# A change to a kernel

A Trainium2 kernel in Tile for eight cores. Each change is traced through the code before it is run; then its result is given, and at the end why.

## The inputs

From the reference program:

~~~python
kernel_name = 'mk_conv_attn_hybrid_d2_conv_nhwc128_r4_942bb1'
~~~

The reference program's inputs, by name, type and shape, before any split over the cores:

~~~text
x: bfloat16 [16, 56, 56, 32]
L0_conv_norm1_g: bfloat16 [32]
L0_conv_norm1_b: bfloat16 [32]
L0_conv_qkv_w: bfloat16 [96, 32]
L0_conv_qkv_b: bfloat16 [96]
L0_conv_out_w: bfloat16 [32, 32]
L0_conv_out_b: bfloat16 [32]
L0_conv_pe_table: bfloat16 [4, 169]
L0_conv_norm2_g: bfloat16 [32]
L0_conv_norm2_b: bfloat16 [32]
L0_conv_mlp_w1: bfloat16 [128, 32]
L0_conv_mlp_b1: bfloat16 [128]
L0_conv_mlp_w2: bfloat16 [32, 128]
L0_conv_mlp_b2: bfloat16 [32]
L1_attn_Wq: bfloat16 [32, 32]
L1_attn_bq: bfloat16 [32]
L1_attn_Wk: bfloat16 [32, 32]
L1_attn_bk: bfloat16 [32]
L1_attn_Wv: bfloat16 [32, 32]
L1_attn_bv: bfloat16 [32]
L1_ffn_gate_w: bfloat16 [16, 32]
L1_ffn_gate_b: bfloat16 [16]
L1_ffn_weight1: bfloat16 [16, 33, 128]
L1_ffn_weight2: bfloat16 [16, 129, 32]
~~~

## The kernel

This version passes the check below.

~~~python
import numpy as np
import ml_dtypes
import concourse.bass as bass
from concourse import mybir
F = mybir.dt.float32
BF = mybir.dt.bfloat16
A = mybir.ActivationFunctionType
O = mybir.AluOpType
X = mybir.AxisListType.X
PSUM = bass.MemoryType.PSUM
NCORES = 8
GRP = [list(range(NCORES))]
def input_shard_spec():
    return {"x": (("core_a", "core_b", "hbm"), None, None, None)}
def _consts():
    cb = {}
    I32 = np.eye(32)
    C = I32 - 1.0 / 32
    cb["ident"] = np.eye(128)
    cb["cblk"] = np.kron(np.eye(4), C)
    cb["vblk"] = np.kron(np.eye(4), np.full((32, 32), 1.0 / 32))
    jr = np.zeros((128, 128))
    for k in range(49):
        jr[k, 48 - k] = 1
        jr[k, 64 + 48 - k] = 1
    jr[64:113] = jr[0:49]
    cb["jrev"] = jr
    om = np.zeros((128, 4, 64))
    for ab in range(2):
        for h in range(4):
            om[ab * 64 : ab * 64 + 49, h, ab * 32 + h * 8 : ab * 32 + h * 8 + 8] = 1
    cb["onesm"] = om.reshape(128, 256)
    bd = np.zeros((128, 4, 32))
    for j in range(4):
        bd[32 * j : 32 * j + 32, j] = 1
    cb["bdmask"] = bd.reshape(128, 128)
    D = np.zeros((128, 32))
    D[:32] = I32
    D[31, :] = -1
    D[:32, 31] = 0
    cb["dmat"] = D
    onec = np.zeros((128, 1))
    onec[31::32] = 1
    cb["onecol"] = np.repeat(onec, 2, axis=1)
    sb = np.zeros((128, 2, 128))
    sb[8, 0] = 1
    sb[10, 1] = 1
    cb["selb"] = sb.reshape(128, 256)
    bd64 = np.zeros((128, 4, 32))
    for j in range(4):
        bd64[16 * j : 16 * j + 16, j] = 1
    cb["bd64"] = bd64.reshape(128, 128)
    cf = {}
    cf["ident"] = np.eye(128)
    cf["avg4"] = np.kron(np.ones((4, 4)) / 4, I32)
    mh = np.zeros((128, 4))
    for p in range(128):
        mh[p, (p % 32) // 8] = 1
    cf["maskh"] = mh
    mj = np.zeros((128, 4))
    for p in range(128):
        mj[p, p // 32] = 1
    cf["maskj"] = mj
    lm = np.zeros((128, 128))
    lm[16:64, :] = -1e30
    lm[0:16, 64:128] = -1e30
    cf["lmask"] = lm
    se = np.zeros((128, 64))
    se[:64] = np.kron(np.ones((4, 4)), np.eye(16))
    cf["sele"] = se
    j8 = np.zeros((128, 4, 8))
    for j in range(4):
        j8[16 * j : 16 * j + 16, j] = 1
    cf["jm8"] = j8.reshape(128, 32)
    return cb, cf
def _pack(d):
    off, o, arrs = {}, 0, []
    for k, v in d.items():
        off[k] = (o, v.shape[1])
        o += v.shape[1]
        arrs.append(v)
    return np.concatenate(arrs, axis=1), off
class K:
    pass
def load_consts(tc, ins, pool, k, _):
    nc = tc.nc
    cb, cf = _consts()
    cbv, cbo = _pack(cb)
    cfv, cfo = _pack(cf)
    cbd = nc.inline_tensor(np.ascontiguousarray(cbv).astype(ml_dtypes.bfloat16), name="cpack_b")
    cfd = nc.inline_tensor(np.ascontiguousarray(cfv).astype(np.float32), name="cpack_f")
    cbt = pool.tile([128, cbv.shape[1]], BF, name="cbt")
    cft = pool.tile([128, cfv.shape[1]], F, name="cft")
    nc.scalar.dma_start(out=cbt[:], in_=cbd[:, :])
    k.xr0 = load_x(tc, ins, pool, 0)
    nc.scalar.dma_start(out=cft[:], in_=cfd[:, :])
    k.b = {n: cbt[:, o : o + w] for n, (o, w) in cbo.items()}
    k.f = {n: cft[:, o : o + w] for n, (o, w) in cfo.items()}
    vr = pool.tile([11, 32], BF, name="vr")
    vr128 = pool.tile([12, 128], BF, name="vr128")
    P = "L0_conv_"
    def row(eng, dst, name, n=32):
        eng.dma_start(out=dst, in_=ins[name][:].rearrange("(a b) -> a b", b=n))
    def load(shape, src, name, eng=nc.scalar):
        t = pool.tile(shape, BF, name=name)
        eng.dma_start(out=t[:], in_=src)
        return t
    row(nc.sync, vr[0:1, :], P + "norm1_g")
    row(nc.sync, vr[1:2, :], P + "norm1_b")
    row(nc.sync, vr[2:5, :], P + "qkv_b")
    row(nc.sync, vr[6:7, :], P + "norm2_g")
    row(nc.sync, vr[5:6, :], P + "out_b")
    row(nc.gpsimd, vr[7:8, :], P + "norm2_b")
    row(nc.gpsimd, vr128[11:12, :], P + "mlp_b1", 128)
    row(nc.gpsimd, vr[8:9, :], P + "mlp_b2")
    row(nc.gpsimd, vr[9:10, :], "L1_attn_bq")
    row(nc.gpsimd, vr[10:11, :], "L1_attn_bv")
    qkvw = load([96, 32], ins[P + "qkv_w"][:, :], "qkvw")
    wo = load([32, 32], ins[P + "out_w"][:, :], "wo")
    w1 = load([128, 32], ins[P + "mlp_w1"][:, :], "w1")
    w2 = load([32, 128], ins[P + "mlp_w2"][:, :], "w2", nc.sync)
    tb = pool.tile([113, 4, 91], BF, name="tb")
    tab = ins[P + "pe_table"]
    for a in range(7):
        src = bass.AP(tab.tensor if hasattr(tab, "tensor") else tab, a, [[13, 7], [169, 4], [1, 85]])
        for o, eng in ((0, nc.sync), (64, nc.scalar)):
            eng.dma_start(out=tb[o + a * 7 : o + a * 7 + 7, :, 0:85], in_=src)
    def later():
        k.raw["aq"] = load([32, 32], ins["L1_attn_Wq"][:, :], "aq", nc.sync)
        k.raw["ak"] = load([32, 32], ins["L1_attn_Wk"][:, :], "ak", nc.sync)
        k.raw["av"] = load([32, 32], ins["L1_attn_Wv"][:, :], "av", nc.sync)
        k.raw["gw"] = load([16, 32], ins["L1_ffn_gate_w"][:, :], "gw", nc.sync)
        k.w1e = load([33, 16, 128], ins["L1_ffn_weight1"][:, :, :].rearrange("e d h -> d e h"), "w1e", nc.sync)
        k.w2e = load([128, 16, 32], ins["L1_ffn_weight2"][:, 0:128, :].rearrange("e h o -> h e o"), "w2e", nc.sync)
        b2e = pool.tile([64, 32], BF, name="b2e")
        for j in range(4):
            nc.sync.dma_start(out=b2e[16 * j : 16 * j + 16, :], in_=ins["L1_ffn_weight2"][:, 128, :])
        k.b2e = b2e
    k.later = later
    k.eps5 = pool.tile([128, 1], F, name="eps5")
    nc.vector.memset(k.eps5[:], 1e-5)
    k.mhalf = pool.tile([128, 16], F, name="mhalf")
    nc.vector.memset(k.mhalf[:], -0.5)
    k.raw = dict(vr=vr, vr128=vr128, qkvw=qkvw, wo=wo, w1=w1, w2=w2, tb=tb)
    return k
def setup(tc, ins, k, pool, ps):
    nc = tc.nc
    vr, vr128, qkvw, wo, w1, w2, tb = (k.raw[n] for n in ("vr", "vr128", "qkvw", "wo", "w1", "w2", "tb"))
    V = nc.vector
    T = nc.tensor
    idb = k.b["ident"]
    bdm = k.b["bdmask"].rearrange("p (j c) -> p j c", j=4)
    def rep4(t, rows, n):
        r = pool.tile([rows, 4, n], BF, name=f"rep{rep4.i}")
        rep4.i += 1
        V.tensor_copy(r[:], t.unsqueeze(1).to_broadcast([rows, 4, n]))
        return r
    rep4.i = 0
    V.tensor_copy(vr128[0:11, :].rearrange("p (j c) -> p j c", j=4), vr[:, :].unsqueeze(1).to_broadcast([11, 4, 32]))
    pt = ps.tile([128, 1024], BF, name="wps", tag="b")
    T.transpose(pt[:, 0:12], vr128[:, :], idb[0:12, 0:12])
    vc = pool.tile([128, 12], F, name="vc")
    vcb = pool.tile([128, 12], BF, name="vcb")
    V.tensor_copy(vc[:], pt[:, 0:12])
    V.tensor_copy(vcb[:], pt[:, 0:12])
    k.vc = vc
    qw4 = rep4(qkvw[:], 96, 32)
    yield
    pt = ps.tile([128, 1024], BF, name="wps", tag="b")
    T.transpose(pt[:, 0:96], qw4[:].rearrange("p j c -> p (j c)"), idb[0:96, 0:96])
    wraw = pool.tile([128, 96], BF, name="wraw")
    wg = pool.tile([128, 96], BF, name="wg")
    V.tensor_copy(wraw[:], pt[:, 0:96])
    V.tensor_scalar(wg[:], pt[:, 0:96], vc[:, 0:1], None, op0=O.mult)
    sq8 = float(1.0 / np.sqrt(8.0))
    def blockdiag(src, name, scale=1.0, dt=BF):
        t = pool.tile([128, 4, 32], dt, name=name)
        V.scalar_tensor_tensor(t[:], src.unsqueeze(1).to_broadcast([128, 4, 32]), scale, bdm, op0=O.mult, op1=O.mult)
        return t[:].rearrange("p j c -> p (j c)")
    k.bdq = blockdiag(wg[:, 0:32], "bdq", sq8)
    k.bdk = blockdiag(wg[:, 32:64], "bdk")
    k.bdv = blockdiag(wg[:, 64:96], "bdv")
    def bc4(ap, n):
        r = rep4(ap, 32, n)
        return r[:].rearrange("p j c -> p (j c)")
    yield
    pf = ps.tile([128, 512], F, name="wpf", tag="b")
    T.matmul(pf[:, 0:1], bc4(wraw[0:32, 0:32], 32), vcb[0:32, 1:2], start=True, stop=True)
    k.biasq = pool.tile([128, 1], F, name="biasq")
    V.tensor_scalar(k.biasq[:], pf[:, 0:1], vc[:, 2:3], sq8, op0=O.add, op1=O.mult)
    yield
    pf = ps.tile([128, 512], F, name="wpf", tag="b")
    T.matmul(pf[0:32, 0:1], wraw[0:32, 64:96], vcb[0:32, 1:2], start=True, stop=True)
    bvt = pool.tile([32, 1], BF, name="bvt")
    V.tensor_scalar(bvt[:], pf[0:32, 0:1], vc[0:32, 4:5], None, op0=O.add)
    yield
    pf = ps.tile([128, 512], F, name="wpf", tag="b")
    T.matmul(pf[:, 0:32], bc4(wo[:, :], 32), k.b["cblk"][0:32, 0:32], start=True, stop=True)
    k.bdo = blockdiag(pf[:, 0:32], "bdo")
    cwo = pool.tile([32, 32], BF, name="cwo")
    V.tensor_copy(cwo[:], pf[0:32, 0:32])
    yield
    pf = ps.tile([128, 512], F, name="wpf", tag="b")
    T.matmul(pf[:, 0:1], bc4(cwo[:, :], 32), bvt[:, :], start=True, stop=False)
    T.matmul(pf[:, 0:1], bc4(k.b["cblk"][0:32, 0:32], 32), vcb[0:32, 5:6], start=False, stop=True)
    k.biaso = pool.tile([128, 1], F, name="biaso")
    V.tensor_copy(k.biaso[:], pf[:, 0:1])
    k.bt = pool.tile([113, 4, 7, 7], BF, name="bt")
    for o in (0, 64):
        V.tensor_copy(k.bt[o : o + 49], tb[o : o + 49].rearrange("p h (r t) -> p h t r", t=13)[:, :, 0:7, :])
    w14 = rep4(w1[:], 128, 32)
    yield
    pt = ps.tile([128, 1024], BF, name="wps", tag="b")
    T.transpose(pt[:, 0:128], w14[:].rearrange("p j c -> p (j c)"), idb)
    w1r = pool.tile([32, 128], BF, name="w1r")
    k.w1g = pool.tile([128, 128], BF, name="w1g")
    V.tensor_copy(w1r[:], pt[0:32, 0:128])
    V.tensor_scalar(k.w1g[:], pt[:, 0:128], vc[:, 6:7], None, op0=O.mult)
    yield
    pf = ps.tile([128, 512], F, name="wpf", tag="b")
    T.matmul(pf[:, 0:1], w1r[:], vcb[0:32, 7:8], start=True, stop=True)
    k.biasm = pool.tile([128, 1], F, name="biasm")
    V.tensor_scalar(k.biasm[:], pf[:, 0:1], vc[:, 11:12], None, op0=O.add)
    yield
    pt = ps.tile([128, 1024], BF, name="wps", tag="b")
    T.transpose(pt[:, 0:32], w2[:], idb[0:32, 0:32])
    aq, ak, av, gw = (k.raw[n] for n in ("aq", "ak", "av", "gw"))
    T.transpose(pt[0:32, 128:160], aq[:], idb[0:32, 0:32])
    T.transpose(pt[0:32, 256:288], ak[:], idb[0:32, 0:32])
    k.w2t = pool.tile([128, 32], BF, name="w2t")
    V.tensor_copy(k.w2t[:], pt[:, 0:32])
    aqt = pool.tile([32, 32], BF, name="aqt")
    akt = pool.tile([32, 32], BF, name="akt")
    V.tensor_copy(aqt[:], pt[0:32, 128:160])
    V.tensor_copy(akt[:], pt[0:32, 256:288])
    s32 = float(1.0 / np.sqrt(32.0))
    yield
    pf = ps.tile([128, 512], F, name="wpf", tag="b")
    akt4 = bc4(akt[:, :], 32)
    T.matmul(pf[:, 0:128], bc4(aqt[:, :], 32), akt4, start=True, stop=True)
    k.a4m = pool.tile([128, 4, 128], BF, name="a4m")
    for j in range(4):
        V.tensor_scalar(k.a4m[:, j, :], pf[:, 0:128], k.f["maskj"][:, j : j + 1], s32, op0=O.mult, op1=O.mult)
    yield
    pf = ps.tile([128, 512], F, name="wpf", tag="b")
    T.matmul(pf[:, 0:1], akt4, vcb[0:32, 9:10], start=True, stop=True)
    k.u = pool.tile([128, 1], F, name="ucol")
    V.tensor_scalar(k.u[:], pf[:, 0:1], s32, None, op0=O.mult)
    yield
    pf = ps.tile([128, 512], F, name="wpf", tag="b")
    T.matmul(pf[:, 0:32], bc4(k.b["dmat"][0:32, :], 32), av[:, :], start=True, stop=True)
    k.w33 = pool.tile([128, 33], BF, name="w33")
    V.tensor_copy(k.w33[:, 0:32], pf[:, 0:32])
    V.tensor_copy(k.w33[:, 32:33], k.b["onecol"][:, 0:1])
    yield
    pf = ps.tile([128, 512], F, name="wpf", tag="b")
    selb = k.b["selb"].rearrange("p (s m) -> p s m", s=2)
    T.matmul(pf[:, 0:32], selb[0:11, 0, :], vr[:, :], start=True, stop=True)
    T.matmul(pf[:, 64:96], selb[0:11, 1, :], vr[:, :], start=True, stop=True)
    k.b2bc = pool.tile([128, 32], F, name="b2bc")
    k.bvbc = pool.tile([128, 32], F, name="bvbc")
    V.tensor_copy(k.b2bc[:], pf[:, 0:32])
    V.tensor_copy(k.bvbc[:], pf[:, 64:96])
    gw4 = rep4(gw[:], 16, 32)
    yield
    pt = ps.tile([128, 1024], BF, name="wps", tag="b")
    T.transpose(pt[:, 0:16], gw4[:].rearrange("p j c -> p (j c)"), idb[0:16, 0:16])
    k.bdg = pool.tile([128, 4, 16], F, name="bdg")
    V.tensor_tensor(k.bdg[:], pt[:, 0:16].unsqueeze(1).to_broadcast([128, 4, 16]), bdm[:, :, 0:16], op=O.mult)
def load_x(tc, ins, pool, img):
    nc = tc.nc
    x = ins["x"]
    xr = pool.tile([112, 28, 32], BF, name=f"xr{img}")
    n = 0
    for c in range(2):
        for half in range(2):
            p0 = c * 56 + half * 28
            cols = [(0, 28, 25)] if half else [(3, 28, 0), (0, 3, 53)]
            rows = [(0, 28, 25)] if c else [(3, 28, 0), (0, 3, 53)]
            for r0, r1, sr in rows:
                for n0, n1, scol in cols:
                    n += 1
                    eng = nc.scalar if img == 0 and n % 2 else nc.sync
                    eng.dma_start(
                        out=xr[p0 + r0 : p0 + r1, n0:n1, :],
                        in_=x[img, sr : sr + r1 - r0, scol : scol + n1 - n0, :],
                    )
    return xr
def load_xu(tc, ins, pool, img):
    nc = tc.nc
    x = ins["x"]
    xu = pool.tile([128, 25, 32], BF, name=f"xu{img}")
    flat = x[img, :, :, :].rearrange("r w c -> (r w) c")
    nc.gpsimd.memset(xu[:, 24, :], 0.0)
    for c in range(2):
        nc.sync.dma_start(out=xu[:, 12 * c : 12 * c + 12, :], in_=flat[1536 * c : 1536 * c + 1536, :].rearrange("(p n) c -> p n c", n=12))
    nc.sync.dma_start(out=xu[0:64, 24, :], in_=flat[3072:3136, :])
    return xu
def together(*gens):
    gens = list(gens)
    while gens:
        for g in list(gens):
            if next(g, gens) is gens:
                gens.remove(g)
        yield
class Stage0:
    def __init__(self, tc, k, st, w, ps, img, vm, xr, xu):
        self.__dict__.update(tc=tc, k=k, st=st, w=w, ps=ps, img=img, vm=vm, xr=xr, xu=xu)
        self.act = img == 0
    def bank(self, name, tag=None, dt=F, n=512):
        return self.ps.tile([128, n], dt, name=name, tag=tag or self.k.tag)
    def copy(self, out, in_):
        nc = self.tc.nc
        nc.scalar.copy(out, in_) if self.act else nc.vector.tensor_copy(out, in_)
    def gn(self):
        nc, k, w = self.tc.nc, self.k, self.w0
        V, S, T, G = nc.vector, nc.scalar, nc.tensor, nc.gpsimd
        idb = k.b["ident"]
        xp = w.tile([112, 7, 4, 32], BF, name="xp", bufs=2)
        V.tensor_copy(xp[:], self.xr[:].rearrange("p (j t) c -> p t j c", j=4))
        yield
        xt_ps = self.bank("xt_ps", dt=BF, n=1024)
        for t in range(7):
            T.transpose(xt_ps[:, 112 * t : 112 * t + 112], xp[:, t, :, :].rearrange("p j c -> p (j c)"), idb[0:112, 0:112])
        stats = w.tile([128, 2, 6], F, name="stats", bufs=2)
        for s in range(2):
            V.bn_stats(stats[:, s, :], xt_ps[:, s * 392 : s * 392 + 392])
        self.xt = w.tile([128, 16, 7, 7], BF, name="xt", bufs=2)
        xv = xt_ps[:, 0:784].rearrange("p (t w r) -> p t w r", t=7, r=7)
        for c in range(2):
            self.copy(self.xt[:, 8 * c : 8 * c + 8].rearrange("p w t r -> p t w r"), xv[:, :, 8 * c : 8 * c + 8, :])
        mv = w.tile([128, 2], F, name="mv", bufs=2)
        V.bn_aggr(mv[:], stats[:])
        me = w.tile([128, 2], F, name="me", bufs=2)
        V.tensor_copy(me[:, 0:1], mv[:, 0:1])
        V.scalar_tensor_tensor(me[:, 1:2], mv[:, 0:1], mv[:, 0:1], mv[:, 1:2], op0=O.mult, op1=O.add)
        yield
        g_ps = self.bank("g_ps")
        T.matmul(g_ps[:, 0:2], k.f["avg4"], me[:], start=True, stop=True)
        gm = w.tile([128, 4], F, name="gm", bufs=2)
        V.tensor_copy(gm[:, 0:2], g_ps[:, 0:2])
        V.tensor_tensor(gm[:, 2:3], gm[:, 0:1], gm[:, 0:1], op=O.mult)
        V.tensor_tensor(gm[:, 3:4], gm[:, 1:2], gm[:, 2:3], op=O.subtract)
        gr = w.tile([128, 2], F, name="gr", bufs=2)
        S.activation(gr[:, 0:1], gm[:, 3:4], A.Ln, bias=k.eps5[:])
        S.activation(gr[:, 1:2], gr[:, 0:1], A.Exp, scale=-0.5)
        self.sc = w.tile([128, 128], BF, name="sc", bufs=2)
        V.tensor_scalar(self.sc[:], k.b["cblk"], gr[:, 1:2], None, op0=O.mult)
        nb = w.tile([128, 1], BF, name="nb", bufs=2)
        V.scalar_tensor_tensor(nb[:], gm[:, 0:1], -1.0, gr[:, 1:2], op0=O.mult, op1=O.mult)
        yield
        cb_ps = self.bank("cb_ps")
        T.matmul(cb_ps[:, 0:1], k.b["cblk"], nb[:], start=True, stop=True)
        self.cbias = w.tile([128, 1], F, name="cbias", bufs=2)
        V.tensor_copy(self.cbias[:], cb_ps[:, 0:1])
    def layernorm(self, zc, bias, out):
        nc, k, w = self.tc.nc, self.k, self.w0
        V, S, T, G = nc.vector, nc.scalar, nc.tensor, nc.gpsimd
        zs = w.tile([128, 392], BF, name="zs", bufs=4)
        sq = w.tile([128, 392], BF, name="sq", bufs=4)
        ln = w.tile([128, 392], F, name="ln", bufs=4)
        rs = w.tile([128, 392], BF, name="rs", bufs=4)
        if self.act:
            S.activation(sq[:], zc[:, 0:392], A.Square, bias=bias)
            V.tensor_scalar(zs[:], zc[:, 0:392], bias, None, op0=O.add)
        else:
            V.tensor_scalar(zs[:], zc[:, 0:392], bias, None, op0=O.add)
            V.tensor_tensor(sq[:], zs[:], zs[:], op=O.mult)
        yield
        vps = self.bank("var_ps")
        T.matmul(vps[:, 0:392], k.b["vblk"], sq[:], start=True, stop=True)
        S.activation(ln[:], vps[:, 0:392], A.Ln, bias=k.eps5[:])
        S.activation(rs[:], ln[:], A.Exp, scale=-0.5)
        V.tensor_tensor(out, zs[:], rs[:], op=O.mult)
    def window(self, c):
        nc, k, w, ps = self.tc.nc, self.k, self.w0, self.ps
        V, S, T, G = nc.vector, nc.scalar, nc.tensor, nc.gpsimd
        zc = self.bank("zc")
        T.matmul(zc[:, 0:392], self.sc[:], self.xt[:].rearrange("p w t r -> p (w t r)")[:, 392 * c : 392 * c + 392], start=True, stop=True)
        hn = w.tile([128, 408], BF, name="hn", bufs=4)
        G.memset(hn[:, 392:408], 0.0)
        yield from self.layernorm(zc, self.cbias[:], hn[:, 0:392])
        yield
        q_ps, k_ps = self.bank("q_ps"), self.bank("k_ps")
        T.matmul(q_ps[:, 0:392], k.bdq, hn[:, 0:392], start=True, stop=True)
        T.matmul(k_ps[:, 0:392], k.bdk, hn[:, 0:392], start=True, stop=True)
        qt = w.tile([128, 392], BF, name="qt", bufs=4)
        if self.act:
            S.activation(qt[:], q_ps[:, 0:392], A.Identity, bias=k.biasq[:])
        else:
            V.tensor_scalar(qt[:], q_ps[:, 0:392], k.biasq[:], None, op0=O.add)
        kt = w.tile([128, 408], BF, name="kt", bufs=4)
        G.memset(kt[:, 392:408], 0.0)
        V.tensor_copy(kt[:, 0:392], k_ps[:, 0:392])
        qbd = w.tile([128, 4, 392], BF, name="qbd", bufs=4)
        for h in range(4):
            V.tensor_scalar(qbd[:, h, :], qt[:], k.f["maskh"][:, h : h + 1], None, op0=O.mult)
        v_ps = self.bank("v_ps")
        for wi in range(8):
            ab, wp = wi % 2, wi // 2
            T.matmul(v_ps[64 * ab : 64 * ab + 64, wp * 128 : wp * 128 + 128], hn[:, wi * 49 : wi * 49 + 64], k.bdv, start=True, stop=True)
        vm = self.vm
        for ab in range(2):
            full = vm[64 * ab : 64 * ab + 49, :]
            dst = bass.AP(full.tensor, full.offset + c * 16 * 256 + ab * 32, [list(full.ap[0]), [256, 16], [72, 4], [1, 8]])
            src = v_ps[64 * ab : 64 * ab + 49, :].rearrange("p (w h d) -> p w h d", h=4, d=8)
            if ab:
                self.copy(dst, src)
            else:
                V.tensor_copy(dst, src)
        yield
        vmv = vm[:].rearrange("p (w h x) -> p w h x", h=4, x=64)
        onesm = k.b["onesm"].rearrange("p (h m) -> p h m", h=4)
        on = w.tile([128, 392], BF, name="on", bufs=4)
        def scores(i2):
            sp = [self.bank(f"sc{j}") for j in range(4)]
            for j in range(4):
                o = 64 * (j % 2)
                bt2 = k.bt[o : o + 49].rearrange("p h t r -> p (h t r)").unsqueeze(1).to_broadcast([49, 2, 196])
                T.matmul(sp[j][:, 0:392], k.b["jrev"][o : o + 49, :], bt2, start=True, stop=False, tile_position=(o, 0), skip_group_check=True)
            for hf in range(2):
                for j in range(4):
                    for ab in range(2):
                        wi = 4 * hf + 2 * i2 + ab
                        T.matmul(
                            sp[j][64 * ab : 64 * ab + 64, hf * 196 : hf * 196 + 196],
                            kt[32 * j : 32 * j + 32, wi * 49 : wi * 49 + 64],
                            qbd[32 * j : 32 * j + 32, :, wi * 49 : wi * 49 + 49],
                            start=False, stop=True, tile_position=(32 * j, 64 * ab), skip_group_check=True,
                        )
            p = w.tile([128, 4, 2, 4, 7, 7], BF, name="pw", bufs=3)
            for j in range(4):
                S.activation(p[:, j].rearrange("p f h t r -> p (f h t r)"), sp[j][:, 0:392], A.Exp)
            return p
        def pv(i2, p):
            oz = self.bank("oz", tag="oz")
            ov = oz[:, 0:196].rearrange("p (r j t) -> p j t r", r=7, j=4)
            zv = oz[:, 196:392].rearrange("p (r j t) -> p j t r", r=7, j=4)
            for j in range(4):
                for h in range(4):
                    for hf in range(2):
                        wp = c * 4 + hf * 2 + i2
                        T.matmul(ov[64 * hf : 64 * hf + 64, j, :, :], vmv[:, wp * 4 + j, h, :], p[:, j, hf, h, :, :],
                                 start=(h == 0), stop=(h == 3), tile_position=(0, 64 * hf), skip_group_check=True)
            for jp in range(2):
                for h in range(4):
                    for hf in range(2):
                        T.matmul(zv[64 * hf : 64 * hf + 64, 2 * jp : 2 * jp + 2, :, :], onesm[:, h, :], p[:, 2 * jp : 2 * jp + 2, hf, h, :, :],
                                 start=(h == 0), stop=(h == 3), tile_position=(0, 64 * hf), skip_group_check=True)
            lz = w.tile([128, 196], F, name="lz", bufs=4)
            rz = w.tile([128, 196], F, name="rz", bufs=4)
            S.activation(lz[:], oz[:, 196:392], A.Ln)
            S.activation(rz[:], lz[:], A.Exp, scale=-1.0)
            V.tensor_tensor(on[:, 196 * i2 : 196 * i2 + 196], oz[:, 0:196], rz[:], op=O.mult)
        p0 = scores(0)
        yield
        p1 = scores(1)
        yield
        pv(0, p0)
        yield
        pv(1, p1)
        yield
        oc = self.bank("oc")
        T.matmul(oc[:, 0:392], k.bdo, on[:], start=True, stop=True)
        h2 = w.tile([128, 392], BF, name="h2", bufs=4)
        yield from self.layernorm(oc, k.biaso[:], h2[:])
        yield
        if not hasattr(self, "gp"):
            self.gp = self.w.tile([128, 3136], BF, name="gp", bufs=2)
        gv = self.gp[:].rearrange("p (i ab r hf c) -> p i ab r hf c", i=4, ab=2, r=7, hf=2)
        for R in range(4):
            hf, ab = R // 2, R % 2
            m_ps = self.bank("m_ps")
            T.matmul(m_ps[:, 0:392], k.w1g[32 * R : 32 * R + 32, :], h2[32 * R : 32 * R + 32, :], start=True, stop=True, tile_position=(32 * R, 0))
            dst = gv[:, 2 * c : 2 * c + 2, ab, :, hf, :]
            src = m_ps[:, 0:392].rearrange("p (i r c) -> p i r c", i=2, r=7)
            if self.act and R % 2:
                S.activation(dst, src, A.Identity, bias=k.biasm[:])
            else:
                V.tensor_scalar(dst, src, k.biasm[:], None, op0=O.add)
            if R % 2:
                yield
    def gelu(self):
        nc, k, w = self.tc.nc, self.k, self.w
        S = nc.scalar
        self.g = w.tile([128, 3200], BF, name="g", bufs=2)
        nc.gpsimd.memset(self.g[:, 3136:3200], 0.0)
        if self.act:
            for c in range(2):
                ins = S.activation(self.g[:, 1568 * c : 1568 * c + 1568], self.gp[:, 1568 * c : 1568 * c + 1568], A.Gelu)
        else:
            ins = S.activation(self.g[:, 0:3136], self.gp[:], A.Gelu)
        with self.tc.issue_after(ins.ins):
            S.preload_act_table_set("natural_log_exp_and_others")
        st, img = self.st, self.img
        self.x1b = st.tile([128, 28, 32], BF, name=f"x1b{img}")
        nc.gpsimd.memset(self.x1b[:, 25:28, :], 0.0)
        self.x1v = st.tile([128, 25, 32], BF, name=f"x1v{img}")
        nc.gpsimd.memset(self.x1v[:, :, 31:32], 1.0)
        self.vh = st.tile([128, 32], BF, name=f"vh{img}")
        self.res = st.tile([128, 25, 32], F, name=f"res{img}")
        self.x1t = [st.tile([128, 3 + c, 128], BF, name=f"x1t{img}_{c}") for c in range(2)]
        self.gt = [st.tile([128, 4 if q < 6 else 1, 128], BF, name=f"gt{img}_{q}") for q in range(7)]
        self.xb = w.tile([128, 25, 32], F, name="xb", bufs=2)
        nc.gpsimd.tensor_tensor(self.xb[:], self.xu[:], k.b2bc[:].unsqueeze(1).to_broadcast([128, 25, 32]), op=O.add)
    def tokens(self, c):
        nc, k, w = self.tc.nc, self.k, self.w
        V, S, T, G = nc.vector, nc.scalar, nc.tensor, nc.gpsimd
        nn = 12 + c
        sl = slice(12 * c, 12 * c + nn)
        g = self.g
        y_ps = self.bank("y_ps")
        for i in range(nn):
            f0 = 1536 * c + i
            ga = g[:, f0 : f0 + 12 * 127 + 1 : 12] if i < 12 else g[:, 3072:3200]
            T.matmul(y_ps[:, i * 32 : i * 32 + 32], ga, k.w2t[:], start=True, stop=True)
        t = w.tile([128, 13, 32], F, name="t", bufs=2)[:, 0:nn, :]
        V.tensor_tensor(t, y_ps[:, 0 : nn * 32].rearrange("p (n c) -> p n c", c=32), self.xb[:, sl, :], op=O.add)
        yield
        sm = w.tile([128, 13], F, name="sm", bufs=2)[:, 0:nn]
        V.tensor_reduce(sm, t, axis=X, op=O.add)
        V.tensor_scalar(sm, sm, 1.0 / 32, None, op0=O.mult)
        tcn = w.tile([128, 13, 32], F, name="tcn", bufs=2)[:, 0:nn, :]
        V.tensor_tensor(tcn, t, sm.unsqueeze(2).to_broadcast([128, nn, 32]), op=O.subtract)
        sq = w.tile([128, 13, 32], F, name="tsq", bufs=2)[:, 0:nn, :]
        if self.act:
            S.activation(sq, tcn, A.Square)
        else:
            G.tensor_tensor(sq, tcn, tcn, op=O.mult)
        vv = w.tile([128, 13], F, name="vv", bufs=2)[:, 0:nn]
        V.tensor_reduce(vv, sq, axis=X, op=O.add)
        rt = w.tile([128, 13], F, name="rt", bufs=2)[:, 0:nn]
        if self.act:
            lt = w.tile([128, 13], F, name="lt", bufs=2)[:, 0:nn]
            S.activation(lt, vv, A.Ln, scale=1.0 / 32, bias=k.eps5[:])
            S.activation(rt, lt, A.Exp, scale=-0.5)
        else:
            V.tensor_scalar(vv, vv, 1.0 / 32, 1e-5, op0=O.mult, op1=O.add)
            G.tensor_tensor(rt, vv, k.mhalf[:, 0:nn], op=O.pow)
        rb = rt.unsqueeze(2).to_broadcast([128, nn, 32])
        V.tensor_tensor(self.x1b[:, sl, :], tcn, rb, op=O.mult)
        yield
        x1t = self.x1t[c]
        tp = self.bank("tp", dt=BF, n=1024)
        nq = 3 + c
        for i in range(nq):
            q = 3 * c + i
            T.transpose(tp[:, 128 * i : 128 * i + 128], self.x1b[:, 4 * q : 4 * q + 4, :].rearrange("p n c -> p (n c)"), k.b["ident"])
        self.copy(x1t[:], tp[:, 0 : 128 * nq].rearrange("p (q m) -> p q m", m=128))
        for i in range(nq):
            q = 3 * c + i
            n4 = 4 if q < 6 else 1
            gps = self.bank("gps")
            for jj in range(n4):
                T.matmul(gps[:, 128 * jj : 128 * jj + 128], k.a4m[:, jj, :], x1t[:, i, :], start=True, stop=True)
            yield
            V.tensor_scalar(self.gt[q][:], gps[:, 0 : 128 * n4].rearrange("p (n m) -> p n m", m=128), k.u[:], None, op0=O.add)
        G.tensor_copy(self.x1v[:, sl, 0:31], self.x1b[:, sl, 0:31])
        if c:
            V.tensor_copy(self.vh[0:64, :], self.x1v[0:64, 24, :])
            V.tensor_copy(self.vh[64:128, :], self.x1v[0:64, 24, :])
        x1 = w.tile([128, 13, 32], F, name="x1", bufs=1)[:, 0:nn, :]
        G.tensor_tensor(x1, tcn, rb, op=O.mult)
        G.tensor_tensor(x1, x1, k.bvbc[:].unsqueeze(1).to_broadcast([128, nn, 32]), op=O.add)
        G.tensor_tensor(self.res[:, sl, :], t, x1, op=O.add)
    def windows(self):
        yield from self.gn()
        yield from together(self.window(0), self.window(1))
    def after(self):
        self.gelu()
        yield
        yield from together(self.tokens(0), self.tokens(1))
    def ktile(self, n):
        jj, q = n % 4, n // 4
        return self.x1t[0 if q < 3 else 1][32 * jj : 32 * jj + 32, q if q < 3 else q - 3, :]
    def gcols(self, B, jj):
        return self.gt[B][32 * jj : 32 * jj + 32, :, :].rearrange("p n q -> p (n q)")
class Attn:
    def __init__(self, tc, k, st, w, ps, s0):
        self.__dict__.update(tc=tc, k=k, st=st, w=w, ps=ps, s0=s0, img=s0.img)
        img = self.img
        nc = tc.nc
        self.t2 = st.tile([128, 28, 32], F, name=f"t2_{img}")
        nc.gpsimd.memset(self.t2[:, 24:28, :], 0.0)
        self.x2b = w.tile([128, 28, 32], BF, name="x2b", bufs=2)
        self.L = w.tile([64, 896], F, name="L", bufs=2)
        self.cand = w.tile([64, 56], F, name="cand", bufs=2)
    def units(self):
        us = []
        for B in range(6):
            us += [(B, [[(n, 0, 512)] for n in range(3 * i, 3 * i + 3)]) for i in range(8)]
            if B % 2 == 0:
                us.insert(len(us) - 2, (B, None))
        bks = [[(4 * q + jj, 64 * q, 64) for q in range(6)] for jj in range(4)]
        us += [(6, bks[0:3]), (6, None), (6, bks[3:4])]
        return us
    def scores(self, B, bks):
        nc, k, w, ps, s0 = self.tc.nc, self.k, self.w, self.ps, self.s0
        S, T = nc.scalar, nc.tensor
        s = k.slots(ps)
        if bks is None:
            k24 = s0.x1t[1][0:32, 3, 0:64]
            ph = w.tile([128, 512], BF, name="ph", bufs=2)
            self.ph[B] = ph
            if B < 6:
                self.ph[B + 1] = ph
                for hb in range(2):
                    T.matmul(s[64 * hb : 64 * hb + 64, 0, :], k24, s0.gcols(B + hb, 0), start=True, stop=True,
                             tile_position=(0, 64 * hb), skip_group_check=True)
                S.activation(ph[:], s[:, 0, :], A.Exp)
            else:
                T.matmul(s[0:64, 0, 0:64], k24, s0.gcols(6, 0)[:, 0:64], start=True, stop=True, tile_position=(0, 0))
                S.activation(ph[0:64, 0:64], s[0:64, 0, 0:64], A.Exp)
            return None
        p = w.tile([128, 3, 512], BF, name="p", bufs=5)
        for b, bk in enumerate(bks):
            for n, c0, cn in bk:
                T.matmul(s[:, b, c0 : c0 + cn], s0.ktile(n), s0.gcols(B, n % 4)[:, 0:cn], start=True, stop=True, tile_position=(32 * (n % 4), 0))
        nb, cc = len(bks), bks[0][-1][1] + bks[0][-1][2]
        S.activation(p[:, 0:nb, 0:cc], s[:, 0:nb, 0:cc], A.Exp)
        return p
    def pv(self, B, bks, p, last):
        T = self.tc.nc.tensor
        s0 = self.s0
        nq = 512 if B < 6 else 64
        if B not in self.acc:
            self.acc[B] = self.ps.tile([128, 512], F, name="acc", tag="acc")
        acc = self.acc[B]
        for b, bk in enumerate(bks):
            for n, c0, cn in bk:
                cg = n % 4
                T.matmul(acc[32 * cg : 32 * cg + 32, 0:nq], s0.x1v[:, n, :], p[:, b, c0 : c0 + cn], start=(n < 4), stop=(n >= 21),
                         tile_position=(0, 32 * cg), skip_group_check=True)
        if last:
            hb = B % 2
            T.matmul(acc[0:32, 0:nq], s0.vh[64 * hb : 64 * hb + 64, :], self.ph[B][64 * hb : 64 * hb + 64, 0:nq], start=False, stop=True,
                     tile_position=(64 * hb, 0), skip_group_check=True)
    def stream(self):
        us = self.units()
        self.ph, self.acc, self.posts, self.lag = {}, {}, [], 4
        pend = []
        for i, (B, bks) in enumerate(us):
            p = self.scores(B, bks)
            if len(pend) == 2:
                self.retire(pend.pop(0))
            self.step_post()
            if p is not None:
                pend.append((B, bks, p, i + 1 == len(us) or us[i + 1][0] != B))
            yield
        self.lag = 1
        for u in pend:
            self.retire(u)
        while self.posts:
            self.step_post()
            yield
    def retire(self, pend):
        B, bks, p, last = pend
        self.pv(*pend)
        if last:
            self.posts.append(self.post(B))
            next(self.posts[-1])
    def step_post(self):
        if self.posts and next(self.posts[0], self) is self:
            self.posts.pop(0)
    def post(self, B):
        nc, k, w, ps, s0 = self.tc.nc, self.k, self.w, self.ps, self.s0
        V, S, T, G = nc.vector, nc.scalar, nc.tensor, nc.gpsimd
        nq = 512 if B < 6 else 64
        acc = self.acc[B]
        accs = w.tile([128, 512], BF, name="accs", bufs=2)
        V.tensor_copy(accs[:, 0:nq], acc[:, 0:nq])
        yield
        pjt = ps.tile([128, 512], F, name="pj", tag=k.tag)
        pj = pjt[:, 0:132].rearrange("p (n c) -> p n c", c=33)
        rc = w.tile([128, 4], F, name="rc", bufs=2)
        tm = w.tile([128, 4, 32], F, name="tm", bufs=2)
        t2, res = self.t2, s0.res
        if B < 6:
            for nn in range(4):
                T.matmul(pj[:, nn, :], accs[:, 128 * nn : 128 * nn + 128], k.w33[:], start=True, stop=True)
            V.reciprocal(rc[:], pj[:, :, 32])
            V.tensor_tensor(tm[:], pj[:, :, 0:32], rc[:].unsqueeze(2).to_broadcast([128, 4, 32]), op=O.mult)
            V.tensor_tensor(t2[:, 4 * B : 4 * B + 4, :], tm[:], res[:, 4 * B : 4 * B + 4, :], op=O.add)
        else:
            T.matmul(pj[0:64, 0, :], accs[:, 0:64], k.w33[:], start=True, stop=True)
            V.reciprocal(rc[0:64, 0:1], pj[0:64, 0, 32:33])
            V.scalar_tensor_tensor(t2[0:64, 24, :], pj[0:64, 0, 0:32], rc[0:64, 0:1], res[0:64, 24, :], op0=O.mult, op1=O.add)
        t = t2[:, 4 * B : 4 * B + 4, :]
        sm = w.tile([128, 4], F, name="asm", bufs=2)
        V.tensor_reduce(sm[:], t, axis=X, op=O.add)
        V.tensor_scalar(sm[:], sm[:], 1.0 / 32, None, op0=O.mult)
        tcn = w.tile([128, 4, 32], F, name="atcn", bufs=2)
        V.tensor_tensor(tcn[:], t, sm[:].unsqueeze(2).to_broadcast([128, 4, 32]), op=O.subtract)
        sq = w.tile([128, 4, 32], F, name="atsq", bufs=2)
        V.tensor_tensor(sq[:], tcn[:], tcn[:], op=O.mult)
        vv = w.tile([128, 4], F, name="avv", bufs=2)
        V.tensor_reduce(vv[:], sq[:], axis=X, op=O.add)
        V.tensor_scalar(vv[:], vv[:], 1.0 / 32, 1e-5, op0=O.mult, op1=O.add)
        rt = w.tile([128, 4], F, name="art", bufs=2)
        G.tensor_tensor(rt[:], vv[:], k.mhalf[:, 0:4], op=O.pow)
        x2 = w.tile([128, 4, 32], F, name="x2", bufs=2)
        V.tensor_tensor(x2[:], tcn[:], rt[:].unsqueeze(2).to_broadcast([128, 4, 32]), op=O.mult)
        G.tensor_copy(self.x2b[:, 4 * B : 4 * B + 4, :], x2[:])
        for _ in range(self.lag):
            yield
        tp = ps.tile([128, 512], F, name="tp2", tag=k.tag)
        T.transpose(tp[:, 0:128], x2[:].rearrange("p n c -> p (n c)"), k.f["ident"])
        x2t = w.tile([128, 128], F, name="x2t", bufs=2)
        V.tensor_copy(x2t[:], tp[:, 0:128])
        yield
        lp = ps.tile([128, 512], F, name="lp", tag=k.tag)
        T.matmul(lp[0:64, 0:128], k.bdg[:].rearrange("p j e -> p (j e)"), x2t[:], start=True, stop=True)
        Lb = self.L[:, 128 * B : 128 * B + 128]
        if B < 6:
            V.tensor_copy(Lb, lp[0:64, 0:128])
        else:
            V.tensor_tensor(Lb, lp[0:64, 0:128], k.f["lmask"][0:64, :], op=O.add)
        V.max(self.cand[:, 8 * B : 8 * B + 8], Lb)
    def experts(self):
        nc, k, w, ps, img = self.tc.nc, self.k, self.w, self.ps, self.img
        V, S, T, G = nc.vector, nc.scalar, nc.tensor, nc.gpsimd
        L, t2, x2b = self.L, self.t2, self.x2b
        def bank(name):
            return ps.tile([128, 512], F, name=name, tag=k.tag)
        cand = w.tile([64, 8], F, name="cand8", bufs=2)
        V.max(cand[:], self.cand[:])
        cx = w.tile([64, 4, 8], F, name="cx", bufs=2)
        V.tensor_tensor(cx[:], cand[:].unsqueeze(1).to_broadcast([64, 4, 8]), k.f["jm8"][0:64, :].rearrange("p (j m) -> p j m", j=4), op=O.mult)
        cps = bank("cps")
        T.matmul(cps[0:64, 0:32], k.f["sele"][0:64, :], cx[:].rearrange("p j m -> p (j m)"), start=True, stop=True)
        top = w.tile([64, 8], F, name="top", bufs=2)
        V.max(top[:], cps[0:64, 0:32])
        nmx = w.tile([64, 1], F, name="nmx", bufs=2)
        V.tensor_scalar(nmx[:], top[:, 0:1], -1.0, None, op0=O.mult)
        E = w.tile([64, 896], F, name="E")
        zs = w.tile([64, 1], F, name="zsum", bufs=2)
        S.activation(E[:], L[:], A.Exp, bias=nmx[:], accum_out=zs[:])
        Mw = w.tile([64, 896], BF, name="Mw")
        V.scalar_tensor_tensor(Mw[:], L[:], top[:, 7:8], E[:], op0=O.is_ge, op1=O.mult)
        yield
        zp = bank("zp")
        T.matmul(zp[0:64, 0:1], k.f["sele"][0:64, :], zs[:], start=True, stop=True)
        rz = w.tile([64, 1], F, name="rz64", bufs=2)
        V.reciprocal(rz[:], zp[0:64, 0:1])
        dz = w.tile([64, 64], BF, name="dz", bufs=2)
        V.tensor_scalar(dz[:], k.f["ident"][0:64, 0:64], rz[:], None, op0=O.mult)
        yield
        mt_ps = bank("mt_ps")
        for q in range(7):
            T.matmul(mt_ps[:, 64 * q : 64 * q + 64], Mw[:, 128 * q : 128 * q + 128], dz[:], start=True, stop=True)
        mt = w.tile([128, 448], BF, name="mt")
        V.tensor_copy(mt[:], mt_ps[:, 0:448])
        yield
        pp = bank("pp")
        for n in range(25):
            T.matmul(pp[0:32, 0:16], x2b[:, n, :], mt[:, 16 * n : 16 * n + 16], start=(n == 0), stop=(n == 24))
        pl = w.tile([33, 16], BF, name="pl")
        G.memset(pl[32:33, :], 1.0)
        V.tensor_copy(pl[0:32, :], pp[0:32, 0:16])
        yield
        hp = bank("hp")
        for e in range(16):
            T.matmul(hp[:, e : e + 1], k.w1e[:, e, :], pl[:, e : e + 1], start=True, stop=True)
        hT = w.tile([128, 16], BF, name="hT")
        ins = S.activation(hT[:], hp[:, 0:16], A.Gelu)
        if img == 0:
            with self.tc.issue_after(ins.ins):
                S.preload_act_table_set("natural_log_exp_and_others")
        yield
        op = bank("op")
        for e in range(16):
            T.matmul(op[0:32, e : e + 1], k.w2e[:, e, :], hT[:, e : e + 1], start=True, stop=True)
        oT4 = w.tile([32, 4, 16], F, name="oT4")
        V.tensor_copy(oT4[:], op[0:32, 0:16].unsqueeze(1).to_broadcast([32, 4, 16]))
        yield
        rp = bank("rp")
        T.matmul(rp[0:64, 0:128], oT4[:].rearrange("p j e -> p (j e)"), k.f["ident"][0:32, 0:32].unsqueeze(1).to_broadcast([32, 4, 32]), start=True, stop=True)
        ob = w.tile([64, 4, 32], F, name="ob")
        V.tensor_tensor(ob[:], rp[0:64, 0:128].rearrange("p (j c) -> p j c", j=4), k.b2e[:].unsqueeze(1).to_broadcast([64, 4, 32]), op=O.add)
        rs = w.tile([64, 4, 32], BF, name="rsS")
        V.scalar_tensor_tensor(rs[:], ob[:], rz[:], k.b["bd64"][0:64, :].rearrange("p (j c) -> p j c", j=4), op0=O.mult, op1=O.mult)
        yield
        fin = self.st.tile([128, 28, 32], BF, name=f"fin{img}")
        for q0, q1 in ((0, 4), (4, 7)):
            dp = bank("dp")
            for q in range(q0, q1):
                T.matmul(dp[:, 128 * (q - q0) : 128 * (q - q0) + 128], Mw[:, 128 * q : 128 * q + 128], rs[:].rearrange("p j c -> p (j c)"), start=True, stop=True)
            V.tensor_tensor(fin[:, 4 * q0 : 4 * q1, :], t2[:, 4 * q0 : 4 * q1, :], dp[:, 0 : 128 * (q1 - q0)].rearrange("p (n c) -> p n c", c=32), op=O.add)
        self.fin = fin
def body(tc, ins, sink):
    nc = tc.nc
    k = K()
    with tc.sbuf_pool(name="st", bufs=1) as st, tc.sbuf_pool(name="w", bufs=1) as w:
        class PS:
            def __init__(self, pool, bufs):
                self.pool, self.bufs = pool, bufs
            def tile(self, shape, dt, name, tag):
                return self.pool.tile(shape, dt, name=name, tag=tag, bufs=self.bufs[tag])
        nc.scalar.preload_act_table_set("natural_log_exp_and_others")
        load_consts(tc, ins, st, k, [])
        xus = [load_xu(tc, ins, st, 0)]
        k.later()
        xrs = [k.xr0, load_x(tc, ins, st, 1)]
        xus.append(load_xu(tc, ins, st, 1))
        end = object()
        with tc.tile_pool(name="ps0", bufs=1, space=PSUM) as ps_, tc.sbuf_pool(name="w0", bufs=1) as w0:
            vms = []
            for i in range(2):
                vm = w0.tile([128, 32 * 4 * 64], BF, name=f"vm{i}")
                nc.vector.memset(vm[:].bitcast(mybir.dt.uint32), 0)
                vms.append(vm)
            k.tag = "b"
            ps = PS(ps_, {"b": 6, "oz": 2})
            s0, s1 = (Stage0(tc, k, st, w, ps, i, vms[i], xrs[i], xus[i]) for i in range(2))
            s0.w0 = s1.w0 = w0
            su = setup(tc, ins, k, st, ps)
            def img0():
                yield from s0.windows()
                yield from s0.after()
            g0, g1 = img0(), s1.windows()
            next(g0)
            next(su)
            live = [g0, su]
            n = 0
            while live:
                for g in list(live):
                    if next(g, end) is end:
                        live.remove(g)
                n += 1
                if n == 3:
                    live.append(g1)
        with tc.tile_pool(name="ps1", bufs=1, space=PSUM) as ps_, tc.sbuf_pool(name="w1", bufs=1) as w1:
            k.tag = "m"
            ps = PS(ps_, {"s": 2, "acc": 1, "m": 1})
            s0.ps = s1.ps = ps
            k.slots = lambda ps: ps.tile([128, 3, 512], F, name="s", tag="s")
            def finish(at):
                yield from at.experts()
                sink(tc, at.img, at.fin, w1)
            at0, at1 = (Attn(tc, k, st, w1, ps, s) for s in (s0, s1))
            def weave(main, side, every=1):
                live = True
                for i, _ in enumerate(main):
                    if live and i % every == 0:
                        live = next(side, end) is not end
                for _ in side:
                    pass
            weave(at0.stream(), s1.after())
            weave(at1.stream(), finish(at0))
            for _ in finish(at1):
                pass
def gather_sink(outs):
    out = outs[0]
    def sink(tc, i, fin, st):
        nc = tc.nc
        every = st.tile([128, 8, 800], BF, name=f"every{i}")
        finf = fin[:, 0:25, :].rearrange("p n c -> p (n c)")
        with tc.collective(replica_groups=GRP, shared_outs=[every[:]], sems=1) as cc:
            (recv,) = cc.sems
            cc.remote_dma_broadcast_einops(every[:], finf, remote_sem=recv, repeat="R p f -> S p R f")
            cc.wait_inc(recv, 16, acquire=[every[:]])
        ov = out[:, :, :, :].rearrange("(r i) h w c -> i r (h w c)", i=2)[i]
        for c in range(2):
            nc.sync.dma_start(out=ov[:, 49152 * c : 49152 * c + 49152].rearrange("r (p f) -> p r f", p=128), in_=every[:, :, 384 * c : 384 * c + 384])
        nc.scalar.dma_start(out=ov[:, 3072 * 32 :].rearrange("r (p f) -> p r f", p=64), in_=every[0:64, :, 768:800])
    return sink
def kernel(tc, ins, outs):
    body(tc, ins, gather_sink(outs))
~~~

## The check

Each version is built for the chip and then run in the instruction-level simulator with its race detector on. The run must end, and the outputs must be finite and agree with the reference within bounds. A version can fail by a data race, a semaphore race, a deadlock, NaN or inf, wrong values, a read of memory that it has not written, or a refusal by the build. The simulator fills memory that was never written with NaN and refuses most reads of bytes that still belong to an earlier tile. Tile gives a tile its slot at its first write; tiles of one tag take their slots in the order in which the code first writes them, while other ready work may be reordered; a deadlock over slots is found when the kernel is built.

## Change 1, to the kernel above

~~~diff
--- before.py
+++ after.py
@@ -357,8 +357,8 @@
         nc, k, w = self.tc.nc, self.k, self.w0
         V, S, T, G = nc.vector, nc.scalar, nc.tensor, nc.gpsimd
         zs = w.tile([128, 392], BF, name="zs", bufs=4)
-        sq = w.tile([128, 392], BF, name="sq", bufs=4)
-        ln = w.tile([128, 392], F, name="ln", bufs=4)
+        sq = w.tile([128, 392], BF, name="sq", bufs=2)
+        ln = w.tile([128, 392], F, name="ln", bufs=2)
         rs = w.tile([128, 392], BF, name="rs", bufs=4)
         if self.act:
             S.activation(sq[:], zc[:, 0:392], A.Square, bias=bias)
@@ -428,7 +428,7 @@
                             qbd[32 * j : 32 * j + 32, :, wi * 49 : wi * 49 + 49],
                             start=False, stop=True, tile_position=(32 * j, 64 * ab), skip_group_check=True,
                         )
-            p = w.tile([128, 4, 2, 4, 7, 7], BF, name="pw", bufs=3)
+            p = w.tile([128, 4, 2, 4, 7, 7], BF, name="pw", bufs=4)
             for j in range(4):
                 S.activation(p[:, j].rearrange("p f h t r -> p (f h t r)"), sp[j][:, 0:392], A.Exp)
             return p
@@ -447,18 +447,17 @@
                     for hf in range(2):
                         T.matmul(zv[64 * hf : 64 * hf + 64, 2 * jp : 2 * jp + 2, :, :], onesm[:, h, :], p[:, 2 * jp : 2 * jp + 2, hf, h, :, :],
                                  start=(h == 0), stop=(h == 3), tile_position=(0, 64 * hf), skip_group_check=True)
-            lz = w.tile([128, 196], F, name="lz", bufs=4)
-            rz = w.tile([128, 196], F, name="rz", bufs=4)
+            lz = w.tile([128, 196], F, name="lz", bufs=2)
+            rz = w.tile([128, 196], F, name="rz", bufs=2)
             S.activation(lz[:], oz[:, 196:392], A.Ln)
             S.activation(rz[:], lz[:], A.Exp, scale=-1.0)
             V.tensor_tensor(on[:, 196 * i2 : 196 * i2 + 196], oz[:, 0:196], rz[:], op=O.mult)
-        p0 = scores(0)
-        yield
-        p1 = scores(1)
-        yield
-        pv(0, p0)
-        yield
-        pv(1, p1)
+        p = scores(0)
+        yield
+        pv(0, p)
+        p = scores(1)
+        yield
+        pv(1, p)
         yield
         oc = self.bank("oc")
         T.matmul(oc[:, 0:392], k.bdo, on[:], start=True, stop=True)
@@ -547,14 +546,15 @@
             q = 3 * c + i
             T.transpose(tp[:, 128 * i : 128 * i + 128], self.x1b[:, 4 * q : 4 * q + 4, :].rearrange("p n c -> p (n c)"), k.b["ident"])
         self.copy(x1t[:], tp[:, 0 : 128 * nq].rearrange("p (q m) -> p q m", m=128))
+        yield
         for i in range(nq):
             q = 3 * c + i
             n4 = 4 if q < 6 else 1
             gps = self.bank("gps")
             for jj in range(n4):
                 T.matmul(gps[:, 128 * jj : 128 * jj + 128], k.a4m[:, jj, :], x1t[:, i, :], start=True, stop=True)
+            V.tensor_scalar(self.gt[q][:], gps[:, 0 : 128 * n4].rearrange("p (n m) -> p n m", m=128), k.u[:], None, op0=O.add)
             yield
-            V.tensor_scalar(self.gt[q][:], gps[:, 0 : 128 * n4].rearrange("p (n m) -> p n m", m=128), k.u[:], None, op0=O.add)
         G.tensor_copy(self.x1v[:, sl, 0:31], self.x1b[:, sl, 0:31])
         if c:
             V.tensor_copy(self.vh[0:64, :], self.x1v[0:64, 24, :])
@@ -796,59 +796,61 @@
                 self.pool, self.bufs = pool, bufs
             def tile(self, shape, dt, name, tag):
                 return self.pool.tile(shape, dt, name=name, tag=tag, bufs=self.bufs[tag])
-        nc.scalar.preload_act_table_set("natural_log_exp_and_others")
-        load_consts(tc, ins, st, k, [])
-        xus = [load_xu(tc, ins, st, 0)]
-        k.later()
-        xrs = [k.xr0, load_x(tc, ins, st, 1)]
-        xus.append(load_xu(tc, ins, st, 1))
-        end = object()
-        with tc.tile_pool(name="ps0", bufs=1, space=PSUM) as ps_, tc.sbuf_pool(name="w0", bufs=1) as w0:
-            vms = []
-            for i in range(2):
-                vm = w0.tile([128, 32 * 4 * 64], BF, name=f"vm{i}")
-                nc.vector.memset(vm[:].bitcast(mybir.dt.uint32), 0)
-                vms.append(vm)
-            k.tag = "b"
-            ps = PS(ps_, {"b": 6, "oz": 2})
-            s0, s1 = (Stage0(tc, k, st, w, ps, i, vms[i], xrs[i], xus[i]) for i in range(2))
-            s0.w0 = s1.w0 = w0
-            su = setup(tc, ins, k, st, ps)
-            def img0():
-                yield from s0.windows()
-                yield from s0.after()
-            g0, g1 = img0(), s1.windows()
-            next(g0)
-            next(su)
-            live = [g0, su]
-            n = 0
-            while live:
-                for g in list(live):
-                    if next(g, end) is end:
-                        live.remove(g)
-                n += 1
-                if n == 3:
-                    live.append(g1)
-        with tc.tile_pool(name="ps1", bufs=1, space=PSUM) as ps_, tc.sbuf_pool(name="w1", bufs=1) as w1:
-            k.tag = "m"
-            ps = PS(ps_, {"s": 2, "acc": 1, "m": 1})
-            s0.ps = s1.ps = ps
-            k.slots = lambda ps: ps.tile([128, 3, 512], F, name="s", tag="s")
-            def finish(at):
-                yield from at.experts()
-                sink(tc, at.img, at.fin, w1)
-            at0, at1 = (Attn(tc, k, st, w1, ps, s) for s in (s0, s1))
-            def weave(main, side, every=1):
-                live = True
-                for i, _ in enumerate(main):
-                    if live and i % every == 0:
-                        live = next(side, end) is not end
-                for _ in side:
+        EN = mybir.EngineType
+        with tc.manual_schedule(engines={EN.PE, EN.Activation, EN.DVE, EN.Pool}):
+            nc.scalar.preload_act_table_set("natural_log_exp_and_others")
+            load_consts(tc, ins, st, k, [])
+            xus = [load_xu(tc, ins, st, 0)]
+            k.later()
+            xrs = [k.xr0, load_x(tc, ins, st, 1)]
+            xus.append(load_xu(tc, ins, st, 1))
+            end = object()
+            with tc.tile_pool(name="ps0", bufs=1, space=PSUM) as ps_, tc.sbuf_pool(name="w0", bufs=1) as w0:
+                vms = []
+                for i in range(2):
+                    vm = w0.tile([128, 32 * 4 * 64], BF, name=f"vm{i}")
+                    nc.vector.memset(vm[:].bitcast(mybir.dt.uint32), 0)
+                    vms.append(vm)
+                k.tag = "b"
+                ps = PS(ps_, {"b": 6, "oz": 2})
+                s0, s1 = (Stage0(tc, k, st, w, ps, i, vms[i], xrs[i], xus[i]) for i in range(2))
+                s0.w0 = s1.w0 = w0
+                su = setup(tc, ins, k, st, ps)
+                def img0():
+                    yield from s0.windows()
+                    yield from s0.after()
+                g0, g1 = img0(), s1.windows()
+                next(g0)
+                next(su)
+                live = [g0, su]
+                n = 0
+                while live:
+                    for g in list(live):
+                        if next(g, end) is end:
+                            live.remove(g)
+                    n += 1
+                    if n == 3:
+                        live.append(g1)
+            with tc.tile_pool(name="ps1", bufs=1, space=PSUM) as ps_, tc.sbuf_pool(name="w1", bufs=1) as w1:
+                k.tag = "m"
+                ps = PS(ps_, {"s": 2, "acc": 1, "m": 1})
+                s0.ps = s1.ps = ps
+                k.slots = lambda ps: ps.tile([128, 3, 512], F, name="s", tag="s")
+                def finish(at):
+                    yield from at.experts()
+                    sink(tc, at.img, at.fin, w1)
+                at0, at1 = (Attn(tc, k, st, w1, ps, s) for s in (s0, s1))
+                def weave(main, side, every=1):
+                    live = True
+                    for i, _ in enumerate(main):
+                        if live and i % every == 0:
+                            live = next(side, end) is not end
+                    for _ in side:
+                        pass
+                weave(at0.stream(), s1.after())
+                weave(at1.stream(), finish(at0))
+                for _ in finish(at1):
                     pass
-            weave(at0.stream(), s1.after())
-            weave(at1.stream(), finish(at0))
-            for _ in finish(at1):
-                pass
 def gather_sink(outs):
     out = outs[0]
     def sink(tc, i, fin, st):
~~~

### Trace

1. Hunks in order.
   - `layernorm`: tags `sq` and `ln` in `w0` go from 4 slots to 2.
   - `scores`: tag `pw` goes from 3 slots to 4.
   - `pv`: `lz` and `rz` go from 4 to 2. The sequence becomes scores(0) | pv(0), scores(1) | pv(1), one chunk fewer.
   - `tokens`: a `yield` is added after the `x1t` copy, and the `gps` read moves before its `yield`.
   - `body`: everything sits under `tc.manual_schedule` with PE, Activation, DVE and Pool named. Otherwise it is only re-indented.

2. Meaning of the wrapper. Its definition is not printed. The name and argument say that those four engines keep the order of the code. The hazard is then a slot whose release comes, in code order, after the first write that needs it. If every first write finds a slot already released by earlier code, the code order itself satisfies every wait and no cycle exists.

3. Tick table for the first block. `next(g0)` and `next(su)` run chunk 0 before the loop. `gn` has three yields, and its tail joins window chunk W0 in one step. So g0 does gn1 at tick 1, gn2 at tick 2, gn3+W0 at tick 3, and Wj at tick 3+j. `if n == 3: live.append(g1)` starts g1 at tick 4 with gn0, so its W0 is at tick 7 and its Wj at tick 7+j.
   - Chunks: W0 `zc` and squares, W1 variance, W2 q/k/v, W3 scores(0), W4 pv(0)+scores(1), W5 pv(1), W6 `oc` and squares, W7 variance, W8 and W9 MLP.

4. Are two `sq` slots enough? `sq` is written before the `yield` in `layernorm` and read by `T.matmul(vps..., k.b["vblk"], sq[:]...)` after it, so it lives across one tick.
   - Image 0 holds two (windows 0 and 1) over ticks 3 to 4 and 9 to 10. Image 1 holds two over 7 to 8 and 13 to 14.
   - No intervals overlap. At tick 9 g1 is in W2, and at tick 13 g0 has left its windows. The peak is 2 of 2, and each later pair finds both slots read by earlier code.

5. `ln`, `lz`, `rz`: each is written and last read inside one chunk (`ln` feeds the `rs` Exp; `lz` feeds `rz`, and `rz` the multiply into `on`). At most one is live, so two slots suffice.

6. `pw`: is `p` reused safely? In W4 `pv(0, p)` reads the old tile before `p = scores(1)` rebinds the name. Each window therefore holds one tile between chunks. Image 0 uses ticks 6, 7, 8 and image 1 uses 10, 11, 12. Peak held is 2, against 4 slots. The `i2` argument still matches the tile: p from scores(0) goes to i2=0, and from scores(1) to i2=1.

7. PSUM tag `b`, 6 banks. Does any bank live over a yield? `xt_ps`, `g_ps`, `cb_ps`, `zc`, `vps`, `q_ps`, `k_ps`, `v_ps`, `oc`, `m_ps`, `y_ps`, `tp` and every `pt` and `pf` of `setup` are read by ScalarE or VectorE before the next yield. `scores` takes four at once and its four Exp calls drain them. `oz` is drained at the end of `pv`. The peak is 4 of 6, plus 1 of 2 for `oz`.

8. `gps` is the delicate one, since `m` has one bank in the second block. The old order wrote `gps` of c=0, yielded, and wrote `gps` of c=1 before the first read came in the code; under a fixed order that would put the release behind the need. The new lines place `V.tensor_scalar(self.gt[q][:], ...)` ahead of the yield, so the bank is drained first. Trips: c=0 takes 3 chunks, c=1 takes 4, the last with n4=1.

9. Other tenants of `m`: `y_ps` and `tp` in image 1's `tokens`, `pj`, `tp2` and `lp` in `post`, and `cps`, `zp`, `mt_ps`, `pp`, `hp`, `op`, `rp`, `dp` in `experts`. Each is copied or reduced before its yield; both `dp` trips end with the add into `fin`. One bank is enough.

10. `acc`, one bank: `retire` calls `pv` and, when `last`, `next(self.posts[-1])`, which runs the `accs` copy at once, ahead of the next block's first matmul. `s`: every tile is drained by Exp in `scores`. `p` holds two pending plus the current one, 3 of 5. `ph`: tiles for B=0/1, 2/3, 4/5 and 6; the third is made late in B=4, after B=1 has retired. A post takes about 6 steps against 9 or 8 units per block, and `accs` has two slots, so the short tail at B=6 holds at most two.

11. SBUF tags of `tokens`, 2 slots: `t`, `tcn` and `rt` live to the end, one for each c. Image 0 finishes in the first block, since the loop runs until `live` is empty; image 1 begins in the second. `x1` has one slot but is written and read within one chunk. `Mw` and `E` have one slot, and `weave` exhausts finish(at0) before finish(at1).

12. Names from `setup` with the shorter window: su does `bdq` at tick 1, `biasq` 2, `bdo` 4, `biaso` and `bt` 5, `w1g` 6, `biasm` 7, `a4m` 9, `b2bc` 12. Uses: W2 tick 5, W3 tick 6, W6 tick 9, W8 tick 11; `gelu` comes at tick 14 (W10 ends the windows at 13). All are written earlier.

13. DMA starts on fixed queues: the Activation loads precede any compute. In `sink`, `nc.scalar.dma_start` makes the Activation queue wait for peers' data of image 0. Could eight cores wait in a ring? Each core's broadcast reads only its own `fin`, computed earlier in code, so every core likely sends before it stalls. The expansion of the collective is not printed.

14. Space: `pw` adds 3136 bytes per partition; `sq` returns 1568, `ln` 3136, `lz` and `rz` 3136 together. The total falls. No operand or engine changes, and row-tile use of banks is unchanged: `sp[j]` keeps its own bank per j, as the Trainium skill's PSUM page asks for different row tiles writing concurrently.

15. Weighing. Every first write finds a slot released by earlier code, so fixed engine order makes no cycle, and the data flow is the same. The riskiest new access is `sq` with two slots, closed by the four-tick offset from `if n == 3`; next is `gps` on the single `m` bank, closed by the read moved ahead of the yield. What remains uncertain is how the unprinted wrapper treats the collective. A pass is expected.

Verdict before the run: it passes the check (chance of passing: 83 in 100).

### Result

The version passed the check.

## Why change 1 passed

A near version deadlocked:

~~~text
concourse.bass_interp.DeadlockException: Deadlock detected!
Tile tp_1601 (needed by I-1602, InstMatmult from kernel.py::547) is waiting for a slot of tag 'm' of pool 'ps1' (bufs=1); all of that tag's slots are held by gps_1596.
If the tiles on a line above must be live at the same time, raise bufs= for their tag or give some of them another tag.
Core 0, ins I-1603, InstMatmult from kernel.py::547 deadlocked waiting for instruction I-1602, InstMatmult from kernel.py::547 to start in instruction I-1603
Core 0, ins I-1604, InstMatmult from kernel.py::547 deadlocked waiting for instruction I-1603, InstMatmult from kernel.py::547 to start in instruction I-1604
[cut]
~~~

From that version to this one:

~~~diff
--- before.py
+++ after.py
@@ -547,4 +547,5 @@
             T.transpose(tp[:, 128 * i : 128 * i + 128], self.x1b[:, 4 * q : 4 * q + 4, :].rearrange("p n c -> p (n c)"), k.b["ident"])
         self.copy(x1t[:], tp[:, 0 : 128 * nq].rearrange("p (q m) -> p q m", m=128))
+        yield
         for i in range(nq):
             q = 3 * c + i
@@ -553,6 +554,6 @@
             for jj in range(n4):
                 T.matmul(gps[:, 128 * jj : 128 * jj + 128], k.a4m[:, jj, :], x1t[:, i, :], start=True, stop=True)
+            V.tensor_scalar(self.gt[q][:], gps[:, 0 : 128 * n4].rearrange("p (n m) -> p n m", m=128), k.u[:], None, op0=O.add)
             yield
-            V.tensor_scalar(self.gt[q][:], gps[:, 0 : 128 * n4].rearrange("p (n m) -> p n m", m=128), k.u[:], None, op0=O.add)
         G.tensor_copy(self.x1v[:, sl, 0:31], self.x1b[:, sl, 0:31])
         if c:
~~~

The near version broke at tag `m` of `ps1`, one bank (`"m": 1`), which `tokens` of image 1 shares with the attention posts. `together(self.tokens(0), self.tokens(1))` alternates two generators, so a bank still unread at a `yield` meets the other generator's next tile.

The near version's read of `gps` stood after that `yield`. Its message shows this: `tp_1601` waits for tag `m`, held by `gps_1596`. These are image 1's c=1 transpose tile and c=0 product tile: only image 1's `tokens` uses `ps1`, and c=0's `tp` comes before any `gps` there. Image 1 has `self.act` False, so `self.copy(x1t[:], ...)` runs on VectorE. With DVE listed in `tc.manual_schedule`, that copy needs `tp` and stands ahead of the `V.tensor_scalar` that would free `gps`: a cycle. The VectorE part is inferred from the code, as the printed message names only matmuls.

Here `V.tensor_scalar(self.gt[q][:], ...)` precedes the `yield`, so each bank's last read comes before the next first write of the tag.

The starting kernel had the late read too. No manual schedule held it there, so the ready read could be taken ahead of the waiting copy.

The rule comes from the message and the code: under a fixed engine order, a slot's release must not stand behind work that waits for that slot.

The trace in hindsight. The forecast was right, and step 8 decided it: the `gps` read moved ahead of the `yield`. The tick table, slot peaks and byte counts recount correctly.

Step 8's "wrote `gps` of c=1 before the first read" is true but incomplete: c=1's `tp` comes first, and the message stops there. Step 15 calls `sq` the riskiest access; the near run puts it at `gps`.

Step 14's citation closes less than it suggests. Banks j=1, 2 and 3 also take a bias matmul at row 64, 0 and 64, against 32, 64 and 96. The edit leaves this unchanged, and the pass settles nothing for the chip.

Steps 2 and 13 rested on unprinted wrapper and collective code. The near version's deadlock fits step 2's reading of the wrapper, which the pass alone would not show. For step 13, `cc.wait_inc` as called holds no engine: later accesses to `every`, such as the output DMAs, wait for the count, and the pass shows no ring of waiting cores in the simulator.

To carry over. When a Tile kernel's engines are put under a fixed order, check for each tag, above all a one-slot tag shared by interleaved generators, that once all its slots are held, a held tile's last read is written before the `yield` after which another tile of that tag is first written.
